# A change to a kernel

A Trainium2 kernel in raw Bass. Each change is traced through the code before it is run; then its result is given, and at the end why.

## The inputs

From the reference program:

~~~python
kernel_name = 'mk_vit_tower_postln_d1_tok_img256_r4_0890c2'
~~~

The reference program's inputs, by name, type and shape:

~~~text
x: float32 [128, 64, 64, 64]
L0_tok_ln_q_w: float32 [64]
L0_tok_ln_q_b: float32 [64]
L0_tok_Wq: float32 [64, 64]
L0_tok_ln_kv_w: float32 [64]
L0_tok_ln_kv_b: float32 [64]
L0_tok_Wkv: float32 [128, 64]
L0_tok_proj_w: float32 [64, 64]
L0_tok_proj_b: float32 [64]
L0_attn_w_qkv: float32 [64, 192]
L0_attn_w_proj: float32 [64, 64]
L0_attn_b_proj: float32 [64]
L0_attn_slopes: float32 [8]
L0_ffn_router_w: float32 [8, 64]
L0_ffn_w1: float32 [8, 64, 64]
L0_ffn_b1: float32 [8, 64]
L0_ffn_w2: float32 [8, 64, 64]
L0_ffn_b2: float32 [8, 64]
~~~

## The kernel

This version passes the check below. Parts that the changes do not touch are left out, as marked.

~~~python
from contextlib import ExitStack
import concourse.bass as bass
from concourse import mybir
ALU = mybir.AluOpType
ACT = mybir.ActivationFunctionType
AX = mybir.AxisListType.X
F32 = mybir.dt.float32
F16 = mybir.dt.float16
I32 = mybir.dt.int32
def vit_tower_kernel(nc, x, ln_q_w, ln_q_b, Wq, ln_kv_w, ln_kv_b, Wkv, proj_w, proj_b,
                     w_qkv, w_proj, b_proj, slopes, router_w, w1, b1, w2, b2, out):
    P = 128
    B, C, HH, WW = x.shape
    ST = 4
    N = ST * ST
    PX = HH * WW // 2
    HEADS = slopes.shape[0]
# ... lines 18 to 23 stand in the diff
    EPS = 1e-5
    WS = 64.0
# ... lines 26 to 28 left out
    assert (C, D, N, P) == (64, 8, 16, 128) and B % 2 == 0
    def done(i, r, lag, per, plus=0):
        if isinstance(i, int):
            return max(0, max(0, min(UNITS, 4 * i + r - lag + 1)) * per + plus)
# ... lines 33 to 41 left out
    def chain(eng, sem, base):
        n = [0]
        def link(ins):
            n[0] += 1
            ins.then_inc(sem, 1)
            eng.wait_ge(sem, base + n[0])
# ... lines 48 to 59 left out
    with ExitStack() as ctx:
        def sb(name, shape, dt=F32):
            return ctx.enter_context(nc.sbuf_tensor(name, shape, dt))
        def sem(name):
            return ctx.enter_context(nc.semaphore(name))
        ps = ctx.enter_context(nc.psum_tensor("ps", [P, 8, 512], F32))
        psf = ps[:].rearrange("p b c -> p (b c)")
        KB = ps[:, 0, :]
        CB = ps[:, 1, :]
        VB = [ps[:, 2, :], ps[:, 3, :]]
        QB = [ps[:, g, :] for g in range(4)]
        SB = ps[:, 4, :]
        B5 = ps[:, 5, :]
        B6 = ps[:, 6, :]
        B7 = ps[:, 7, :]
        B67 = ps[:, 6:8, :]
        TG = 4 * ST * 2
        sgr = SB.rearrange("p (n w) -> p n w", w=TG)
        ident = sb("ident", [P, P])
        blockmask = sb("blockmask", [P, P])
        headmask = sb("headmask", [P, SL])
        hm4 = sb("hm4", [P, 4])
        w_ckv = sb("w_ckv", [P, 3 * P])
        selk = sb("selk", [P, TG])
        selv = sb("selv", [P, TG])
        selbk = sb("selbk", [P, SL])
# ... lines 86 to 101 stand in the diff
        b1p = sb("b1p", [P, E // 2])
        b2v = sb("b2v", [P, P])
        ld2 = sem("ld2")
        with ExitStack() as early:
            def sb1(name, shape, dt=F32):
                return early.enter_context(nc.sbuf_tensor(name, shape, dt))
# ... lines 108 to 118 left out
            pos = sb1("pos", [P, 3])
            slb = sb1("slb", [P, 8])
            nsl = sb1("nsl", [P, 8])
            bprow64 = sb1("bprow64", [P, 64])
# ... lines 123 to 125 left out
            l2 = sb1("l2", [P, P])
            vs = sb1("vs", [P, 2, N * P])
            kqs = sb1("kqs", [P, ST, PX // ST])
# ... lines 129 to 131 left out
            ssq = sb1("ssq", [P, 4])
# ... lines 133 to 135 left out
            yrs = sb1("yrs", [P, N, 3])
            eps_c = sb1("eps_c", [P, 1])
            mxb = sb1("mxb", [P, SL])
            sb2 = sb1("sb2", [P, SL])
# ... lines 140 to 146 left out
            red = sb1("red", [P, P])
            qps = sb1("qps", [P, P])
            hT = sb1("hT", [P, 2, P])
# ... lines 150 to 154 left out
            VW = 4 * D + D
            vpad = sb1("vpad", [P, 2, SL * VW])
            vpl = sb1("vpl", [P, P])
            kpl = sb1("kpl", [P, P])
# ... lines 159 to 168 stand in the diff
            s_set = sem("s_set")
            s_dve0 = sem("s_dve0")
            s_act0 = sem("s_act0")
            s_pe0 = sem("s_pe0")
# ... lines 173 to 210 left out
            vk_ev = sem("vk_ev")
# ... lines 212 to 219 left out
            o_done = sem("o_done")
            oT_done = sem("oT_done")
# ... lines 222 to 229 stand in the diff
            NV = 2
            NM = 2
            def heads(ap):
                return ap.rearrange("p (m c) -> p m c", c=C)
            def row(ap, n):
                return ap.unsqueeze(0).to_broadcast([P, n])
            @block.sync
            def _(sp):
                sp.wait_ge(s_zero, 9)
                todo = [
# ... lines 240 to 245 left out
                    (bprow64[:], row(b_proj, 64)), (slb[:], row(slopes, 8)),
                ]
                for m in range(2):
                    r = slice(64 * m, 64 * m + 64)
                    todo += [
                        (pb_col[r, :], proj_b.unsqueeze(1)),
                        (w_aq[r, 64 * m:64 * m + 64], w_qkv[:, 0:64]),
# ... lines 253 to 262 stand in the diff
                    for b in range(ST):
                        sp.dma_start(xb[:, r, b * PX // ST:(b + 1) * PX // ST].rearrange("p (a w) -> p a w", w=WW),
                                     xr[r // 2, r % 2, b, bass.ds(i, 1)].rearrange("o p a w -> (o p) a w")).then_inc(
# ... lines 266 to 268 left out
                late_todo = []
                for m in range(2):
                    h = slice(64 * m, 64 * m + 64)
# ... lines 272 to 278 stand in the diff
                assert len(late_todo) == LOADS2
                for dst, src in late_todo:
                    sp.dma_start(dst, src, allow_slow_non_contiguous=True).then_inc(ld2, 16)
                with sp.Fori(1, UNITS // 4) as i:
                    for r in range(4):
                        load(i, r)
            @block.tensor
            def _(pe):
# ... lines 287 to 295 stand in the diff
                    W = 4 * D
                    def selected():
                        if there(i, r, 1):
# ... lines 299 to 301 left out
                            for b in range(ST):
                                nc.tensor.matmul(B7[b * TG:(b + 1) * TG, :], selk[:], kqs[:, b, :], start=True,
                                                 stop=False)
                            for b in range(ST):
                                mm = nc.tensor.matmul(B7[b * TG:(b + 1) * TG, :], selv[:], sqs[:, b, :],
                                                      start=False, stop=True)
                            mm.then_inc(sel_pe, 1)
# ... lines 309 to 324 left out
                    def keys(j):
# ... lines 326 to 328 left out
                        for m in range(2):
                            own = slice(m * C, (m + 1) * C)
# ... lines 331 to 333 left out
                        for m in range(2):
                            own = slice(m * C, (m + 1) * C)
                            mm = nc.tensor.matmul(CB[(1 - m) * C:(2 - m) * C, :],
                                                  w_ckv[own, m * C:(m + 1) * C], xv[own, j],
                                                  start=True, stop=True)
                        mm.then_inc(kc_pe, 1)
# ... lines 340 to 344 left out
                    def values(v):
# ... lines 346 to 348 left out
                        for d in (2 * v, 2 * v + 1):
                            for b in range(ST):
                                n = (d % 2) * ST + b
                                for m, h in ((0, 0), (1, 1), (0, 1), (1, 0)):
                                    own = slice(m * C, (m + 1) * C)
                                    mm = nc.tensor.matmul(VB[m][h * C:(h + 1) * C, n * C:(n + 1) * C],
# ... lines 355 to 357 left out
                        mm.then_inc(v_pe, 1)
                    def queries():
                        if there(i, r, -1):
                            pe.wait_ge(xs_done, done(i, r, -1, 1))
                            pe.wait_ge(vk_ev, done(i, r, 3, 2))
                            if s == 1:
                                pe.wait_ge(st_ev, pairs(i, r, 0, 2))
                            for m in range(2):
                                own = slice(m * C, (m + 1) * C)
                                mm = nc.tensor.matmul(B67[:, m, 0:P], red[own, :], w_qc[own, :], start=True, stop=True)
                            mm.then_inc(qp_pe, 1)
                    def queries_turned():
                        if there(i, r, -1):
                            pe.wait_ge(q2_done, done(i, r, -1, 1))
                            pe.wait_ge(qp_ev, done(i, r, -1, 1))
                            nc.tensor.transpose(B7[:, 0:P], q2[:], ident[:]).then_inc(tq_pe, 1)
                    def attn_qk():
                        if there(i, r, 3):
                            pe.wait_ge(hT_done, done(i, r, 3, 1))
                            nc.tensor.matmul(B6[:, 0:P], w_aq[:], hT[:, o, :], start=True, stop=True)
                            nc.tensor.matmul(B6[:, P:2 * P], w_ak[:], hT[:, o, :], start=True,
                                             stop=True).then_inc(qk_pe, 1)
                    def attn_vk():
                        if there(i, r, 3):
                            pe.wait_ge(qk_ev, done(i, r, 3, 2))
# ... lines 383 to 389 stand in the diff
                        if there(i, r, 4):
# ... lines 391 to 400 left out
                    def attend():
                        if not there(i, r, 4):
                            return
                        pe.wait_ge(lt_done, done(i, r, 5, 1))
                        pe.wait_ge(vk_ev, done(i, r, 4, 2))
                        pe.wait_ge(mask_done, done(i, r, 4, NM))
                        for jj in range(4):
                            for g in range(4):
                                at = g * 4 * VW + jj * W
                                mm = nc.tensor.matmul(B5[g * W:(g + 1) * W, 0:P], vpad[:, s, at:at + W],
                                                      sm[:, (4 * g + jj) * P:(4 * g + jj + 1) * P], start=(jj == 0),
                                                      stop=(jj == 3 and s == 0))
                        if s == 1:
                            pe.wait_ge(sb_done, pairs(i, r, -1))
                            pe.wait_ge(qd_done, pairs(i, r, -1))
                            mm = nc.tensor.matmul(B5[:, 0:P], sblk[:], qdm[:], start=False, stop=True)
                        mm.then_inc(o_done, 1)
                    def aggregated():
                        if there(i, r, 2):
                            pe.wait_ge(agg_done, done(i, r, 2, 1))
                            pe.wait_ge(qp_ev, done(i, r, -1, 1))
                            pe.wait_ge(vk_ev, done(i, r, 3, 2))
                            nc.tensor.transpose(B6[:, 0:P], aggn[:], ident[:]).then_inc(agT_pe, 1)
# ... lines 424 to 427 left out
                                             stop=True).then_inc(pj_done, 1)
# ... lines 429 to 440 stand in the diff
                    scores()
# ... lines 442 to 464 left out
            def _(act):
                nc.scalar.preload_act_table_set('natural_log_exp_and_others')
                act.wait_ge(s_dve0, 1)
# ... lines 468 to 470 left out
                nc.scalar.activation(qd_tok[:], scr[:, 2, :], ACT.Exp, scale=pos[:, 0:1]).then_inc(s_act0, 1)
                act.wait_ge(s_dve0, 2)
                def step(i, r):
                    s = r % 2
                    o = 1 - s
                    def squares(src, dst, to=None):
                        return nc.scalar.activation(src if to is None else to, src, ACT.Square, accum_out=dst)
# ... lines 478 to 482 left out
                    def values(v):
                        if there(i, r, 0):
                            act.wait_ge(v_pe, done(i, r, 1, NV, v + 1))
                            act.wait_ge(pv_ch, done(i, r, 2, ST, 2 * v + 2 - ST))
                            nc.scalar.activation(
                                vs[:, s, v * 8 * P:(v + 1) * 8 * P].rearrange("p (n m c) -> p m n c", m=2, c=C),
                                ps[:, 2:4, :].rearrange("p m (n c) -> p m n c", c=C), ACT.Copy).then_inc(vs_done, 1)
                    def gather(j):
                        if there(i, r, -1):
# ... lines 492 to 495 left out
                            nc.scalar.activation(
                                xd[:, j, :].rearrange("p (b t) -> p b t", b=ST),
                                xb[:, f, :].rearrange("p (b t d) -> p d b t", b=ST, d=ST)[:, j],
                                ACT.Copy).then_inc(xd_done, 1)
                    if there(i, r, 1):
                        act.wait_ge(sel_pe, done(i, r, 1, 1))
                        act.wait_ge(tr_pe, done(i, r, 2, 1))
                        nc.scalar.activation(ssb[:], B7, ACT.Copy).then_inc(sev_done, 1)
                    if there(i, r, 3):
# ... lines 505 to 510 left out
                        nc.scalar.activation(qT[:, o, :], B6[:, 0:P], ACT.Copy, scale=ATT_SCALE).then_inc(qk_ev, 1)
                        nc.scalar.activation(kT[:, o, :], B6[:, P:2 * P], ACT.Copy).then_inc(qk_ev, 1)
# ... lines 513 to 519 stand in the diff
                        act.wait_ge(lt_done, done(i, r, 5, 1))
                        nc.scalar.activation(
                            vpad[:, o, :].rearrange("p (m h w) -> p m h w", m=2, w=VW)[:, :, :, 0:D],
                            B67[:, :, 0:C].rearrange("p m (h d) -> p m h d", d=D), ACT.Copy).then_inc(vk_ev, 1)
                        if s == 1:
                            act.wait_ge(s_pe, pairs(i, r, -1))
# ... lines 526 to 532 stand in the diff
                        act.wait_ge(pr_done, done(i, r, 5, 1))
                        nc.scalar.activation(oT[:], B5[:, 0:P], ACT.Copy).then_inc(oT_done, 1)
                    values(0)
                    if there(i, r, -1):
                        act.wait_ge(qp_pe, done(i, r, -1, 1))
                        act.wait_ge(tq_pe, done(i, r, 0, 1))
                        nc.scalar.activation(heads(qps[:]), B67[:, :, 0:C], ACT.Copy)
# ... lines 540 to 546 stand in the diff
                    act.wait_ge(den_done, done(i, r, 2, 1))
                    act.wait_ge(newt_ch, (4 * i + r + 2) * 3)
                    act.wait_ge(qp_ev, done(i, r, -1, 1))
                    act.wait_ge(ln_sq, done(i, r, 5, 1))
                    link(nc.scalar.activation(sgr[:, 0:4, 18:19], ssq[:].unsqueeze(2), ACT.Copy))
# ... lines 552 to 577 left out
            def _(pool):
# ... lines 579 to 595 left out
                def step(i, r):
                    s = r % 2
                    o = 1 - s
                    if there(i, r, 2):
# ... lines 600 to 610 left out
                        for j in range(2):
                            pool.wait_ge(pv_ch, done(i, r, 2, ST, j - 1))
                            nc.gpsimd.tensor_tensor(pv[:, j * 4 * P:(j + 1) * 4 * P], pv[:, j * 4 * P:(j + 1) * 4 * P],
                                                    pv[:, (j + 2) * 4 * P:(j + 3) * 4 * P],
                                                    ALU.add).then_inc(pv_done, 1)
                    if there(i, r, 3):
                        pool.wait_ge(qk_ev, done(i, r, 3, 2))
                        pool.wait_ge(sc_done, done(i, r, 5, 4))
                        nc.gpsimd.tensor_tensor(
                            qm[:, o, :].rearrange("p (j c) -> p j c", c=P),
                            qT[:, o, :].unsqueeze(1).to_broadcast([P, 4, P]),
                            hm4[:].unsqueeze(2).to_broadcast([P, 4, P]), ALU.mult).then_inc(qm_done, 1)
                        pool.wait_ge(vk_ev, done(i, r, 3, 2))
                        nc.gpsimd.tensor_tensor(htok[:, o, :], htok[:, o, :], bp_row[:],
                                                ALU.add).then_inc(hb_done, 1)
                    if there(i, r, -2):
                        f = (r + 2) % 4
                        H = PX // 4
# ... lines 629 to 631 left out
                        for h in range(2):
                            ins = nc.gpsimd.tensor_tensor(xt[:, h * H:(h + 1) * H], xb[:, f, h * H:(h + 1) * H],
# ... lines 634 to 640 left out
                        nc.gpsimd.tensor_tensor(red[:], xp[:, 0, :], xp[:, 1, :], ALU.add).then_inc(xs_done, 1)
                units(pool, step)
            @block.vector
            def _(dve):
                dve.wait_ge(s_pool0, 7)
                dve.wait_ge(ld_w, 16 * LOADS)
# ... lines 647 to 656 left out
                link(V.tensor_reduce(hm4[:], headmask[:].rearrange("p (g j) -> p j g", j=4), AX, ALU.add))
# ... lines 658 to 660 left out
                link(V.tensor_copy(pos[:, 0:1], posi[:]))
                link(V.tensor_scalar(pos[:, 1:2], pos[:, 0:1], -1.0, float(P), ALU.mult, ALU.add))
                link(V.tensor_scalar(nsl[:], slb[:], -1.0, None, ALU.mult))
# ... lines 664 to 670 stand in the diff
                for j, g_at in ((0, 0), (1, 2), (2, 2)):
                    link(V.tensor_tensor(rows[:, j, :], rows[:, j, :], lnb[:, g_at, :], ALU.mult))
                    link(V.tensor_reduce(col[:, 2:3], rows[:, j, :], AX, ALU.add))
                    link(V.tensor_scalar(col[:, 3:4], col[:, 2:3], -1.0 / C, None, ALU.mult))
                    link(V.tensor_scalar(rows[:, j, :], rows[:, j, :], col[:, 3:4], None, ALU.add))
# ... lines 676 to 680 left out
                link(V.scalar_tensor_tensor(w_ckv[:, 0:P], blockmask[:], -1.0 / C, ident[:], ALU.mult, ALU.add))
                for m in range(2):
                    h = slice(m * C, (m + 1) * C)
# ... lines 684 to 694 stand in the diff
                    link(V.tensor_scalar(w_qc[h, 0:C], ps[h, 0, m * C:(m + 1) * C], 1.0 / N, None, ALU.mult))
                for j, dst in ((1, w_ckv[:, 2 * P:3 * P]), (2, w_ckv[:, P:2 * P]), (3, w_pj[:])):
# ... lines 697 to 705 stand in the diff
                    def keys(j):
                        if there(i, r, 0):
# ... lines 708 to 711 left out
                            V.tensor_tensor(kqs[:, j, :].rearrange("p (t d) -> p t d", d=ST),
# ... lines 713 to 715 left out
                    def mask(f):
                        if there(i, r, 4):
# ... lines 718 to 720 left out
                            V.tensor_tensor(sm[:, f * 1024:(f + 1) * 1024].rearrange("p (h c) -> p h c", c=P),
                                            ps[:, 2 * f:2 * f + 2, :].rearrange("p g (h c) -> p (g h) c", c=P),
                                            decay[:], ALU.mult).then_inc(mask_done, 1)
                    if there(i, r, 3):
                        dve.wait_ge(pj_done, done(i, r, 3, 1))
# ... lines 726 to 732 stand in the diff
                        dve.wait_ge(h1_done, done(i, r, 6, 1))
                        dve.wait_ge(hb_done, done(i, r, 5, 1))
# ... lines 735 to 745 stand in the diff
                    mask(1)
                    keys(0)
                    if there(i, r, 2):
                        dve.wait_ge(pv_done, done(i, r, 2, 2))
                        V.tensor_reduce(agg[:], pv[:, 0:8 * P].rearrange("p (n c) -> p c n", c=P), AX,
                                        ALU.add).then_inc(agg_ch, 1)
                        dve.wait_ge(agg_ch, done(i, r, 2, 1))
                        dve.wait_ge(agT_pe, done(i, r, 3, 1))
                        V.tensor_tensor(aggn[:].rearrange("p (j d) -> p j d", d=D),
                                        agg[:].rearrange("p (j d) -> p j d", d=D),
                                        rden[:].unsqueeze(2).to_broadcast([P, SL, D]), ALU.mult).then_inc(agg_done, 1)
# ... lines 757 to 764 left out
                    if there(i, r, -1):
                        dve.wait_ge(tq_pe, done(i, r, 0, 1))
                        for m in range(2):
                            ins = V.tensor_scalar(q2[:, m * C:(m + 1) * C], qps[:, m * C:(m + 1) * C],
                                                  yrs[:, 2 + m, 2:3], None, ALU.mult)
                        ins.then_inc(q2_done, 1)
# ... lines 771 to 775 left out
                    if there(i, r, 1):
# ... lines 777 to 779 left out
                        link(V.tensor_tensor(mxb[:], sbias, mx[:], ALU.add))
                        link(V.tensor_tensor(sb2[:], sbias, mxb[:], ALU.subtract))
                        V.tensor_tensor(sn, sn, sb2[:].unsqueeze(1).to_broadcast([P, N, SL]),
                                        ALU.add).then_inc(s3_done, 1)
# ... lines 784 to 791 stand in the diff
                        dve.wait_ge(s_pe, pairs(i, r, -1))
                        V.tensor_tensor(kd[:].rearrange("p (m h d) -> p m h d", m=2, d=D),
                                        kpl[:].rearrange("p (m h d) -> p m h d", m=2, d=D),
                                        kdec[:].unsqueeze(1).unsqueeze(3).to_broadcast([P, 2, HEADS, D]),
# ... lines 796 to 800 left out
                    if there(i, r, 1):
# ... lines 802 to 805 left out
                        V.tensor_reduce(den[:], sn.rearrange("p n j -> p j n"), AX, ALU.add).then_inc(den_done, 1)
# ... lines 807 to 811 left out
        NP = E // 2
        T = 8
        with ExitStack() as late:
            def sb2(name, shape, dt=F32):
                return late.enter_context(nc.sbuf_tensor(name, shape, dt))
            b2h = sb2("b2h", [P, P], F16)
            b2l = sb2("b2l", [P, P], F16)
            selj = sb2("selj", [P, E])
# ... lines 820 to 826 stand in the diff
            comb = sb2("comb", [P, T, E])
            cmb = sb2("cmb", [P, 2, 4, 64], F16)
            top = sb2("top", [P, 8, T])
            rank = sb2("rank", [P, E])
            st = sb2("st", [P, 2, 4 * P])
            tokT = sb2("tokT", [P, 4, 4 * P])
            cbT = sb2("cbT", [P, 2, 4 * P], F16)
            hid = sb2("hid", [P, 4, 2, 4 * P])
            yT = sb2("yT", [P, 4 * P])
            y = sb2("y", [P, 2, 4 * P])
            y2 = sb2("y2", [P, 4 * P])
            nst = sb2("nst", [P, 4, 8])
            yrs2 = sb2("yrs2", [P, 2, 8])
            outb = sb2("outb", [P, 2, 4 * P])
            z2 = sem("z2")
            w_ch = sem("w_ch")
            w_set = sem("w_set")
# ... lines 844 to 851 stand in the diff
            comb_done = sem("comb_done")
            tr_c = sem("tr_c")
# ... lines 854 to 867 left out
            UB = [ps[:, 0:2, :], ps[:, 2:4, :]]
            BB = [ps[:, 4, :], ps[:, 5, :]]
            YB = ps[:, 6, :]
            TB = ps[:, 7, :]
# ... lines 872 to 874 left out
            def gdone(i, r, lag, per, plus=0):
                if isinstance(i, int):
                    return max(0, max(0, min(G, 4 * i + r - lag + 1)) * per + plus)
                return i * (4 * per) + (r - lag + 1) * per + plus
            def gthere(i, r, lag):
                return not isinstance(i, int) or 0 <= 4 * i + r - lag < G
# ... lines 881 to 895 left out
            def _(pool):
                nc.gpsimd.memset(cmb[:], 0.0).then_inc(z2, 1)
# ... lines 898 to 910 stand in the diff
                        pool.wait_ge(out_done[s], 64 * (2 * i + (r - 2) // 2))
                        nc.gpsimd.tensor_tensor(
                            outb[:, s, :].rearrange("p (t c) -> p t c", c=C),
                            y[:, s, :].rearrange("p (t c) -> p t c", c=C),
# ... lines 915 to 921 stand in the diff
                        nc.gpsimd.tensor_tensor(y2[:], y[:, o, :], y[:, o, :], ALU.mult).then_inc(sq_done, 1)
                groups(pool, step)
            @block2.sync
            def _(sp):
                def store(i, s):
                    sp.wait_ge(y_done, i * 2 + (s + 1))
# ... lines 928 to 933 left out
                with sp.Fori(0, G // 2) as i:
                    store(i, 0)
                    store(i, 1)
                for s in range(2):
                    sp.wait_ge(out_done[s], G // 2 * 64)
            @block2.tensor
            def _(pe):
                pe.wait_ge(ld2, 16 * LOADS2)
# ... lines 942 to 967 stand in the diff
                        mm.then_inc(tr_c, 1)
                def up(i, r, p, ahead=0):
                    if gthere(i, r, -ahead):
                        pe.wait_ge(gelu_done, gdone(i, r, -ahead, NP, p - NP - 1))
                        if p == 0:
                            pe.wait_ge(ev_t, gdone(i, r, -ahead, 1))
                        for m in range(2):
                            h = slice(64 * m, 64 * m + 64)
                            mm = nc.tensor.matmul(UB[p % 2][:, m, :], w1p[h, p, :], tokT[h, (r + ahead) % 4, :],
                                                  start=True, stop=True)
                        mm.then_inc(up_done, 1)
# ... lines 979 to 994 left out
                def down(i, r, p, back=0):
                    if gthere(i, r, back):
                        pe.wait_ge(hc_done, gdone(i, r, back, 2 * NP, 2 * p + 2 - 2 * NP))
                        for m in range(2):
                            h = slice(64 * m, 64 * m + 64)
                            mm = nc.tensor.matmul(YB[h, :], w2p[:, p, :], hid[:, p, m, :], start=False,
                                                  stop=(p == NP - 1), skip_group_check=True)
                        mm.then_inc(dn_done, 1)
                def turn_back(i, r):
                    if gthere(i, r, 1):
                        pe.wait_ge(ev_c, gdone(i, r, -1, 1))
                        pe.wait_ge(ev_yt, gdone(i, r, 1, 1))
                        for k in range(4):
                            mm = nc.tensor.transpose(TB[:, k * P:(k + 1) * P], yT[:, k * P:(k + 1) * P], ident[:])
                        mm.then_inc(tr_y, 1)
                def step(i, r):
                    up(i, r, 1)
                    turn_tokens(i, r)
# ... lines 1013 to 1019 stand in the diff
                    up(i, r, 3)
# ... lines 1021 to 1029 left out
            def _(act):
                act.wait_ge(ld2, 16 * LOADS2)
                def tokens(i, r):
# ... lines 1033 to 1044 stand in the diff
                        act.wait_ge(comb_done, gdone(i, r, -1, 1))
                        nc.scalar.activation(top[:, 5, :], top[:, 4, :], ACT.Tanh, scale=0.5).then_inc(th_done, 1)
                def weights(i, r):
                    if gthere(i, r, -1):
                        act.wait_ge(tr_c, gdone(i, r, -1, 1))
                        nc.scalar.activation(cbT[0:64, 1 - r % 2, :], TB[0:64, :], ACT.Copy).then_inc(ev_c, 1)
                def gelu(i, r, p, ahead=0):
                    if gthere(i, r, -ahead):
                        act.wait_ge(up_done, gdone(i, r, -ahead, NP, p + 1 - NP))
                        act.wait_ge(dn_done, gdone(i, r, 1 - ahead, NP, p + 1 - NP))
                        nc.scalar.activation(hid[:, p, :, :], UB[p % 2], ACT.Gelu,
                                             bias=b1p[:, p:p + 1]).then_inc(gelu_done, 1)
                def summed(i, r):
                    if gthere(i, r, 1):
                        act.wait_ge(dn_done, gdone(i, r, 1, NP))
                        act.wait_ge(tr_y, gdone(i, r, 2, 1))
                        nc.scalar.activation(yT[:], YB, ACT.Copy, scale=0.5).then_inc(ev_yt, 1)
                def turned(i, r):
                    if gthere(i, r, 1):
                        act.wait_ge(tr_y, gdone(i, r, 1, 1))
                        act.wait_ge(y_done, gdone(i, r, 3, 1))
                        nc.scalar.activation(y[:, 1 - r % 2, :], TB, ACT.Copy).then_inc(ev_y, 1)
                def step(i, r):
                    gelu(i, r, 1)
# ... lines 1069 to 1075 stand in the diff
                    gelu(i, r, 0, 1)
                    halves(i, r)
                groups(act, step)
            @block2.vector
            def _(dve):
                V = nc.vector
                dve.wait_ge(z2, 1 + E)
                dve.wait_ge(ld2, 16 * LOADS2)
# ... lines 1084 to 1092 left out
                link(V.tensor_tensor(selj[:], selj[:], ident[:, 32 + E:32 + 2 * E], ALU.add))
                link(V.tensor_copy(ident16[:], ident[:]))
                V.tensor_copy(sel[:], selj[:].unsqueeze(2).to_broadcast([P, E, C])).then_inc(w_set, 1)
                def over_e(ap):
                    return ap.unsqueeze(2).to_broadcast([P, T, E])
                rank_b = rank[:].unsqueeze(1).to_broadcast([P, T, E])
                first, at1, second, at2, gap, half, share1, share2 = [top[:, j, :] for j in range(8)]
                def choose(i, r):
# ... lines 1101 to 1108 stand in the diff
                    link(V.tensor_tensor(ra[:], ra[:], rank_b, ALU.mult))
                    link(V.tensor_reduce(at1, ra[:], AX, ALU.max))
                    link(V.tensor_tensor(ra[:], ra[:], over_e(at1), ALU.is_equal))
                    link(V.scalar_tensor_tensor(rest[:], ra[:], -3.0e38, l, ALU.mult, ALU.add))
# ... lines 1113 to 1119 left out
                def share(i, r):
# ... lines 1121 to 1133 left out
                    V.tensor_tensor(cg[:, :, E:2 * E], comb[:], cg[:, :, 0:E],
                                    ALU.subtract).then_inc(comb_done, 1)
# ... lines 1136 to 1190 left out
~~~

## The check

Each version is built for the chip and then run in the instruction-level simulator with its race detector on. The run must end, and the outputs must be finite and agree with the reference within bounds. A version can fail by a data race, a semaphore race, a deadlock, NaN or inf, wrong values, a read of memory that it has not written, or a refusal by the build. The simulator fills memory that was never written with NaN and refuses most reads of bytes that still belong to an earlier tile.

## Change 1, to the kernel above

~~~diff
--- before.py
+++ after.py
@@ -18,6 +18,7 @@
     D = C // HEADS
     E = router_w.shape[0]
     SL = 2 * HEADS
+    CR = C + E
     UNITS = B
     TOK_SCALE = float(C) ** -0.5
     ATT_SCALE = float(D) ** -0.5
@@ -86,16 +87,16 @@
         w_qc = sb("w_qc", [P, P])
         w_pj = sb("w_pj", [P, P])
         w_aq = sb("w_aq", [P, P])
-        w_av = sb("w_av", [P, 3 * C])
+        w_av = sb("w_av", [P, 2 * C + CR])
         w_ak = sb("w_ak", [P, P])
-        w_ap = sb("w_ap", [P, P])
-        bp_row = sb("bp_row", [P, P])
+        w_ap = sb("w_ap", [P, 2 * CR])
+        bp_row = sb("bp_row", [P, 2 * CR])
         bv_col = sb("bv_col", [P, 1])
         pb_col = sb("pb_col", [P, 1])
         decay = sb("decay", [P, HEADS, P])
         kdec = sb("kdec", [P, HEADS])
         qdec = sb("qdec", [P, P])
-        h1 = sb("h1", [P, UNITS, P])
+        h1 = sb("h1", [P, UNITS, 2 * CR])
         w1p = sb("w1p", [P, E // 2, P])
         w2p = sb("w2p", [P, E // 2, C])
         rt = sb("rt", [P, 2 * E])
@@ -159,10 +160,10 @@
             kd = sb1("kd", [P, P])
             qdm = sb1("qdm", [P, P])
             sblk = sb1("sblk", [P, P])
-            htok = sb1("htok", [P, 2, P])
+            htok = sb1("htok", [P, 2, 2 * CR])
             qm = sb1("qm", [P, 2, 4 * P])
             oT = sb1("oT", [P, P])
-            lt = sb1("lt", [P, P])
+            lt = sb1("lt", [P, 2 * CR])
             ld_w = sem("ld_w")
             s_zero = sem("s_zero")
             s_pool0 = sem("s_pool0")
@@ -222,8 +223,8 @@
             pr_done = sem("pr_done")
             lt_done = sem("lt_done")
             h1_done = sem("h1_done")
-            LOADS = 26
-            LOADS2 = 2 * (4 * (E // 2) + 1 + 2)
+            LOADS = 28
+            LOADS2 = 2 * (4 * (E // 2) + 2)
             block = early.enter_context(nc.Block())
             xr = x.rearrange("(i q n) c (s a b) w -> q s b i (n c) a w", q=2, n=2, s=2, b=ST)
             NL = ST
@@ -253,10 +254,11 @@
                         (w_av[r, 0:C], w_qkv[:, 128:192]),
                         (w_av[r, C:2 * C], w_qkv[:, 64:128]),
                         (w_ak[r, 64 * m:64 * m + 64], w_qkv[:, 64:128]),
-                        (w_ap[r, 64 * m:64 * m + 64], w_proj),
+                        (w_ap[r, CR * m:CR * m + C], w_proj),
                     ]
+                    todo += [(rt[r, m * E:(m + 1) * E], router_w.rearrange("e c -> c e"))]
                 for dst, src in todo:
-                    sp.dma_start(dst, src).then_inc(ld_w, 16)
+                    sp.dma_start(dst, src, allow_slow_non_contiguous=True).then_inc(ld_w, 16)
                 assert len(todo) == LOADS
                 def load(i, r):
                     sp.wait_ge(kc_pe, done(i, r, 4, ST))
@@ -272,7 +274,6 @@
                     for p in range(E // 2):
                         late_todo += [(w1p[h, p, 0:C], w1[2 * p, :, :]), (w1p[h, p, C:P], w1[2 * p + 1, :, :]),
                                       (w2p[h, p, :], w2[2 * p + m, :, :]), (b1p[h, p:p + 1], b1[2 * p + m, :].unsqueeze(1))]
-                    late_todo += [(rt[h, m * E:(m + 1) * E], router_w.rearrange("e c -> c e"))]
                     for hl in range(2):
                         at = 32 * m + hl * E
                         late_todo += [(b2v[at:at + E, h], b2)]
@@ -287,9 +288,15 @@
                 pe.wait_ge(s_dve0, 1)
                 for j in range(4):
                     nc.tensor.transpose(ps[:, 0, j * P:(j + 1) * P], cat[:, j, :], ident[:])
+                for j in range(2):
+                    nc.tensor.transpose(ps[:, 2, j * P:(j + 1) * P], kqs[:, 0, j * P:(j + 1) * P], ident[:])
                 pe.wait_ge(s_act0, 1)
                 nc.tensor.transpose(ps[:, 1, 2 * P:3 * P], qd_tok[:], ident[:]).then_inc(s_pe0, 1)
                 pe.wait_ge(s_dve0, 2)
+                for j, t in enumerate((kqs[:, 1, 0:P], w_ckv[:, 0:P], kqs[:, 1, P:2 * P])):
+                    mm = nc.tensor.matmul(ps[:, 3, j * 2 * E:(j + 1) * 2 * E], t, rt[:], start=True, stop=True)
+                mm.then_inc(s_pe0, 1)
+                pe.wait_ge(s_dve0, 3)
                 def step(i, r):
                     s = r % 2
                     o = 1 - s
@@ -383,7 +390,7 @@
                             pe.wait_ge(sev_done, done(i, r, 1, 1))
                             for m in range(2):
                                 own = slice(m * C, (m + 1) * C)
-                                mm = nc.tensor.matmul(B67[:, m, 0:3 * C], hT[own, o, :], w_av[own, :], start=True,
+                                mm = nc.tensor.matmul(B67[:, m, 0:2 * C + CR], hT[own, o, :], w_av[own, :], start=True,
                                                       stop=True)
                             mm.then_inc(vk_pe, 1)
                     def scores():
@@ -429,12 +436,12 @@
                     def attended():
                         if there(i, r, 4):
                             pe.wait_ge(oT_done, done(i, r, 4, 1))
-                            nc.tensor.matmul(B5[:, P:2 * P], oT[:], w_ap[:], start=True, stop=True).then_inc(pr_done, 1)
+                            nc.tensor.matmul(B5[:, P:P + 2 * CR], oT[:], w_ap[:], start=True, stop=True).then_inc(pr_done, 1)
                     def state():
                         if there(i, r, 5) and s == 1:
                             pe.wait_ge(kd_done, pairs(i, r, -1))
                             pe.wait_ge(oT_done, done(i, r, 5, 1))
-                            nc.tensor.matmul(B5[:, 2 * P:3 * P], kd[:], vpl[:], start=True,
+                            nc.tensor.matmul(B5[:, 3 * P:4 * P], kd[:], vpl[:], start=True,
                                              stop=True).then_inc(s_pe, 1)
                     state()
                     selected()
@@ -513,7 +520,7 @@
                     if there(i, r, 5):
                         act.wait_ge(lt_done, done(i, r, 5, 1))
                         for m in range(2):
-                            ins = squares(lt[:, m * C:(m + 1) * C], ssq[:, m:m + 1], l2[:, m * C:(m + 1) * C])
+                            ins = squares(lt[:, m * CR:m * CR + C], ssq[:, m:m + 1], l2[:, m * C:(m + 1) * C])
                         ins.then_inc(ln_sq, 1)
                     if there(i, r, 3):
                         act.wait_ge(vk_pe, done(i, r, 3, 1))
@@ -526,7 +533,8 @@
                             act.wait_ge(kd_done, pairs(i, r, -1))
                             nc.scalar.activation(heads(vpl[:]), B67[:, :, 0:C], ACT.Copy).then_inc(st_ev, 1)
                             nc.scalar.activation(heads(kpl[:]), B67[:, :, C:2 * C], ACT.Copy).then_inc(st_ev, 1)
-                        nc.scalar.activation(heads(htok[:, o, :]), B67[:, :, 2 * C:3 * C], ACT.Copy).then_inc(vk_ev, 1)
+                        nc.scalar.activation(htok[:, o, :].rearrange("p (m c) -> p m c", c=CR),
+                                             B67[:, :, 2 * C:2 * C + CR], ACT.Copy).then_inc(vk_ev, 1)
                     centred(0)
                     if there(i, r, 4):
                         act.wait_ge(o_done, done(i, r, 4, 1))
@@ -540,7 +548,7 @@
                         for m in range(2):
                             ins = squares(B67[:, m, C:2 * C], ssq[:, 2 + m:3 + m], l2[:, m * C:(m + 1) * C])
                         ins.then_inc(qp_ev, 1)
-                        nc.scalar.activation(h1[:, bass.ds(4 * i + r + 1, 1), :], red[:].unsqueeze(1),
+                        nc.scalar.activation(h1[:, bass.ds(4 * i + r + 1, 1), 0:P], red[:].unsqueeze(1),
                                              ACT.Copy, scale=1.0 / N).then_inc(rcp_done, 1)
                     link, n = chain(act, rs_ch, (4 * i + r + 2) * 4)
                     act.wait_ge(tr_pe, done(i, r, 1, 1))
@@ -664,7 +672,7 @@
                 for m in range(2):
                     link(V.tensor_copy(scr[:, 2, m * C:(m + 1) * C].rearrange("p (h d) -> p h d", d=D),
                                        nsl[:].unsqueeze(2).to_broadcast([P, HEADS, D])))
-                    link(V.tensor_copy(bp_row[:, m * C:(m + 1) * C], bprow64[:]))
+                    link(V.tensor_copy(bp_row[:, m * CR:m * CR + C], bprow64[:]))
                 for j, b_at, dst in ((0, 1, col[:, 0:1]), (1, 3, col[:, 1:2]), (2, 3, bv_col[:])):
                     link(V.tensor_tensor(scr[:, 3, 0:C], rows[:, j, :], lnb[:, b_at, :], ALU.mult))
                     link(V.tensor_reduce(dst, scr[:, 3, 0:C], AX, ALU.add))
@@ -684,11 +692,13 @@
                     link(V.tensor_scalar(w_qc[h, C:2 * C], w_ckv[h, m * C:(m + 1) * C], 1.0 / N, None, ALU.mult))
                     link(V.tensor_copy(w_av[h, 2 * C:3 * C], w_ckv[h, m * C:(m + 1) * C]))
                 for t in (w_ap, bp_row):
-                    th = t[:].rearrange("p (m c) -> p m c", c=C)
+                    th = t[:].rearrange("p (m c) -> p m c", c=CR)[:, :, 0:C]
                     link(V.tensor_reduce(col[:, 4:6], th, AX, ALU.add))
                     link(V.tensor_scalar(col[:, 6:8], col[:, 4:6], -1.0 / C, None, ALU.mult))
                     link(V.tensor_tensor(th, th, col[:, 6:8].unsqueeze(2).to_broadcast([P, 2, C]), ALU.add))
-                V.tensor_copy(pos[:, 2:3], pos[:, 1:2]).then_inc(s_dve0, 1)
+                link(V.tensor_copy(heads(kqs[:, 0, 0:P]), w_ap[:].rearrange("p (m c) -> p m c", c=CR)[:, :, 0:C]))
+                V.tensor_copy(heads(kqs[:, 0, P:2 * P]),
+                              bp_row[:].rearrange("p (m c) -> p m c", c=CR)[:, :, 0:C]).then_inc(s_dve0, 1)
                 dve.wait_ge(s_pe0, 1)
                 for m in range(2):
                     h = slice(m * C, (m + 1) * C)
@@ -697,9 +707,18 @@
                     link(V.tensor_tensor(dst, ps[:, 0, j * P:(j + 1) * P], blockmask[:], ALU.mult))
                 link(V.tensor_scalar(w_ckv[:, P:3 * P], w_ckv[:, P:3 * P], WS, None, ALU.mult))
                 link(V.tensor_copy(qdec[:], ps[:, 1, 2 * P:3 * P]))
+                link(V.tensor_copy(kqs[:, 1, 0:2 * P], ps[:, 2, 0:2 * P]))
                 V.tensor_tensor(decay[:], decay[:], tril[:].unsqueeze(1).to_broadcast([P, HEADS, P]),
                                 ALU.mult).then_inc(s_dve0, 1)
-                dve.wait_ge(s_dve0, 2)
+                dve.wait_ge(s_pe0, 2)
+                for t, j in ((w_ap, 0), (bp_row, 2)):
+                    link(V.tensor_copy(t[:].rearrange("p (m c) -> p m c", c=CR)[:, :, C:CR],
+                                       ps[:, 3, j * 2 * E:(j + 1) * 2 * E].rearrange("p (m e) -> p m e", e=E)))
+                for m in range(2):
+                    h = slice(m * C, (m + 1) * C)
+                    ins = V.tensor_copy(w_av[h, 3 * C:2 * C + CR], ps[h, 3, (2 + m) * E:(3 + m) * E])
+                ins.then_inc(s_dve0, 1)
+                dve.wait_ge(s_dve0, 3)
                 def step(i, r):
                     s = r % 2
                     o = 1 - s
@@ -726,7 +745,7 @@
                         dve.wait_ge(vk_pe, done(i, r, 5, 1))
                         dve.wait_ge(rcp_done, done(i, r, 3, 1))
                         V.scalar_tensor_tensor(hT[:, o, :].unsqueeze(1), B6[:, P:2 * P].unsqueeze(1), pb_col[:, 0:1],
-                                               h1[:, bass.ds(4 * i + r - 3, 1), :],
+                                               h1[:, bass.ds(4 * i + r - 3, 1), 0:P],
                                                ALU.add, ALU.add).then_inc(hT_done, 1)
                     if there(i, r, 5):
                         dve.wait_ge(pr_done, done(i, r, 5, 1))
@@ -735,11 +754,11 @@
                         dve.wait_ge(ln_sq, done(i, r, 6, 1))
                         if s == 1:
                             dve.wait_ge(s_pe, pairs(i, r, -1))
-                        V.tensor_tensor(lt[:], B5[:, P:2 * P], htok[:, o, :], ALU.add).then_inc(lt_done, 1)
+                        V.tensor_tensor(lt[:], B5[:, P:P + 2 * CR], htok[:, o, :], ALU.add).then_inc(lt_done, 1)
                         if s == 1:
                             dve.wait_ge(o_done, done(i, r, 5, 1))
                             V.tensor_tensor(sblk[:].rearrange("p (j d) -> p j d", d=D),
-                                            B5[:, 2 * P:3 * P].rearrange("p (j d) -> p j d", d=D),
+                                            B5[:, 3 * P:4 * P].rearrange("p (j d) -> p j d", d=D),
                                             headmask[:].unsqueeze(2).to_broadcast([P, SL, D]),
                                             ALU.mult).then_inc(sb_done, 1)
                     mask(0)
@@ -784,8 +803,8 @@
                     keys(3)
                     if there(i, r, 5):
                         for m in range(2):
-                            ins = V.tensor_scalar(h1[:, bass.ds(4 * i + r - 5, 1), m * C:(m + 1) * C],
-                                                  lt[:, m * C:(m + 1) * C].unsqueeze(1), yrs[:, m, 2:3], None, ALU.mult)
+                            ins = V.tensor_scalar(h1[:, bass.ds(4 * i + r - 5, 1), m * CR:(m + 1) * CR],
+                                                  lt[:, m * CR:(m + 1) * CR].unsqueeze(1), yrs[:, m, 2:3], None, ALU.mult)
                         ins.then_inc(h1_done, 1)
                     if there(i, r, 3) and s == 1:
                         dve.wait_ge(st_ev, pairs(i, r, 0, 2))
@@ -820,7 +839,6 @@
             sel = sb2("sel", [P, E, C], F16)
             ident16 = sb2("ident16", [P, P], F16)
             wst = sb2("wst", [P, 2, NP])
-            lg = sb2("lg", [P, 2, T, E])
             ra = sb2("ra", [P, T, E])
             rb = sb2("rb", [P, T, E])
             rest = sb2("rest", [P, T, E])
@@ -844,8 +862,6 @@
             st_b = sem("st_b")
             tr_t = sem("tr_t")
             ev_t = sem("ev_t")
-            lg_pe = sem("lg_pe")
-            lg_done = sem("lg_done")
             rt_ch = sem("rt_ch")
             gap_done = sem("gap_done")
             th_done = sem("th_done")
@@ -898,13 +914,14 @@
                 for e in range(E):
                     nc.gpsimd.memset(rank[:, e:e + 1], float(E - e)).then_inc(z2, 1)
                 def tokens_of(i, r, ahead):
-                    return h1[:, bass.ds(i * 16 + 4 * (r + ahead), 4), :]
+                    return h1[:, bass.ds(i * 16 + 4 * (r + ahead), 4), :].rearrange(
+                        "p k (m c) -> p k m c", c=CR)[:, :, :, 0:C]
                 def step(i, r):
                     s = r % 2
                     o = 1 - s
                     if gthere(i, r, -3):
                         pool.wait_ge(tr_t, gdone(i, r, -1, 1))
-                        nc.gpsimd.tensor_copy(st[:, o, :].rearrange("p (k c) -> p k c", c=P),
+                        nc.gpsimd.tensor_copy(st[:, o, :].rearrange("p (k m c) -> p k m c", m=2, c=C),
                                               tokens_of(i, r, 3)).then_inc(st_b, 1)
                     if gthere(i, r, 2):
                         pool.wait_ge(y_ch, gdone(i, r, 2, YCH))
@@ -915,7 +932,7 @@
                             yrs2[:, s, :].unsqueeze(2).to_broadcast([P, T, C]), ALU.mult).then_inc(y_done, 1)
                     if gthere(i, r, 1):
                         pool.wait_ge(ev_y, gdone(i, r, 1, 1))
-                        yv = y[:, o, :].rearrange("p (k c) -> p k c", c=P)
+                        yv = y[:, o, :].rearrange("p (k m c) -> p k m c", m=2, c=C)
                         nc.gpsimd.tensor_tensor(yv, yv, tokens_of(i, r, -1), ALU.add).then_inc(add_done, 1)
                         pool.wait_ge(add_done, gdone(i, r, 1, 1))
                         pool.wait_ge(y_ch, gdone(i, r, 2, YCH, 1 - YCH))
@@ -942,26 +959,19 @@
                 def turn_tokens(i, r):
                     if gthere(i, r, -2):
                         pe.wait_ge(st_b, gdone(i, r, -2, 1))
-                        pe.wait_ge(lg_done, gdone(i, r, -1, 1))
+                        pe.wait_ge(ev_t, gdone(i, r, -1, 1))
                         pe.wait_ge(ev_c, gdone(i, r, 0, 1))
                         pe.wait_ge(ev_y, gdone(i, r, 2, 1))
                         for k in range(4):
                             mm = nc.tensor.transpose(TB[:, k * P:(k + 1) * P], st[:, r % 2, k * P:(k + 1) * P],
                                                      ident[:])
                         mm.then_inc(tr_t, 1)
-                def logits(i, r):
-                    if gthere(i, r, -2):
-                        pe.wait_ge(ev_t, gdone(i, r, -2, 1))
-                        for k in range(4):
-                            mm = nc.tensor.matmul(TB[:, k * 2 * E:(k + 1) * 2 * E],
-                                                  tokT[:, (r + 2) % 4, k * P:(k + 1) * P], rt[:], start=True, stop=True)
-                        mm.then_inc(lg_pe, 1)
                 def turn_weights(i, r):
                     if gthere(i, r, -1):
                         if isinstance(i, int) and 4 * i + r == -1:
                             pe.wait_ge(w_set, 1)
                         pe.wait_ge(comb_done, gdone(i, r, -1, 1))
-                        pe.wait_ge(lg_done, gdone(i, r, -2, 1))
+                        pe.wait_ge(ev_t, gdone(i, r, -2, 1))
                         for k in range(4):
                             mm = nc.tensor.matmul(TB[0:64, k * P:(k + 1) * P], cmb[:, 1 - r % 2, k, :], ident16[:],
                                                   start=True, stop=True)
@@ -1013,7 +1023,6 @@
                     spread(i, r, 0)
                     down(i, r, NP - 1, 1)
                     up(i, r, 2)
-                    logits(i, r)
                     spread(i, r, 1)
                     bias2(i, r)
                     down(i, r, 0)
@@ -1033,12 +1042,6 @@
                     if gthere(i, r, -2):
                         act.wait_ge(tr_t, gdone(i, r, -2, 1))
                         nc.scalar.activation(tokT[:, (r + 2) % 4, :], TB, ACT.Copy).then_inc(ev_t, 1)
-                def logits(i, r):
-                    if gthere(i, r, -2):
-                        act.wait_ge(lg_pe, gdone(i, r, -2, 1))
-                        act.wait_ge(comb_done, gdone(i, r, 0, 1))
-                        nc.scalar.activation(lg[:, r % 2, :, :].rearrange("p t e -> p (t e)"), TB[:, 0:T * E],
-                                             ACT.Copy).then_inc(lg_done, 1)
                 def halves(i, r):
                     if gthere(i, r, -2):
                         act.wait_ge(gap_done, gdone(i, r, -2, 1))
@@ -1069,7 +1072,6 @@
                     tokens(i, r)
                     summed(i, r)
                     gelu(i, r, 2)
-                    logits(i, r)
                     gelu(i, r, 3)
                     weights(i, r)
                     turned(i, r)
@@ -1101,8 +1103,7 @@
                     if not gthere(i, r, -2):
                         return
                     link, n = chain(dve, rt_ch, gdone(i, r, -1, RCH))
-                    l = lg[:, r % 2, :, :]
-                    dve.wait_ge(lg_done, gdone(i, r, -2, 1))
+                    l = h1[:, bass.ds(i * 16 + 4 * (r + 2), 4), :].rearrange("p k (m c) -> p (k m) c", c=CR)[:, :, C:CR]
                     dve.wait_ge(comb_done, gdone(i, r, -1, 1))
                     link(V.tensor_reduce(first, l, AX, ALU.max))
                     link(V.tensor_tensor(ra[:], l, over_e(first), ALU.is_equal))
~~~

### Trace

1. The hunks, in order:
- `CR = C + E`. The width-3C, P and 2P buffers `w_av`, `w_ap`, `bp_row`, `h1`, `htok` and `lt` widen to CR halves.
- `LOADS` 26→28 and `LOADS2` per-half term 1+2→2; the `rt` load moves to the first list.
- PE setup: two transposes into bank 2, three matmuls into bank 3, `s_pe0` reaches 2, `s_dve0` reaches 3.
- `attn_vk` gets width 2C+CR. `attended` writes B5 from P for 2·CR. `state` moves to 3P:4P.
- ACT: squares, `htok` and `h1` slices.
- DVE setup: `kqs` as scratch and fills of the new columns. DVE steps: `hT`, `lt`, `sblk`, `h1` slices.
- Second block: `lg`, `lg_pe`, `lg_done` and both `logits` are removed. `tokens_of` becomes 4-D, `turn_tokens` and `turn_weights` wait on `ev_t`, and `choose` reads `h1`.

2. Sizes. `top` and `T = 8` stand beside `E // 2` pairs with NP = 4 (`hid` has four), so E = 8, CR = 72 and 2·CR = 144. `kqs[:, b, :]` streams into all 512 columns of B7, so `kqs` is [128, 4, 512] and slices 0:256 fit.

3. Load counts. Each half adds one entry to `todo`: 26 + 2 = 28. The late list loses one per half: 2·(16+3) = 38 becomes 2·(16+2) = 36. Both asserts hold. The new source `e c -> c e` is strided, and the loop now passes the allow flag. Off-diagonal zeros of `rt` come from a memset in omitted lines; the sync queue still waits `s_zero, 9` first, as it did for the late load.

4. Setup ordering. DVE waits `ld_w`, so `rt` has landed before `s_dve0` = 1. The first `kqs` copy is linked and the second carries the increment; each fills 128 columns of `kqs[:, 0]`. PE transposes them into bank 2 before the transpose that increments `s_pe0`. TensorE matmuls complete in program order, so `s_pe0 >= 1` covers bank 2. DVE copies bank 2 to `kqs[:, 1, 0:256]`, linked, then raises `s_dve0` to 2. PE then writes bank 3 and raises `s_pe0` to 2; DVE waits 2, reads bank 3, raises `s_dve0` to 3, and PE waits 3. Could these waits form a cycle, or could two engines share a bank? Each wait names an increment strictly before it, and the accesses to banks 2 and 3 alternate.

5. Does ACT start too early, having waited only for 2? Its reader of banks 2 and 3 waits on `v_pe`, which PE raises only after 3. Pool reads `bp_row` behind `vk_ev`, which descends from `vk_pe`. After DVE's setup copies no one writes `kqs` before DVE's own step, which follows its wait for `s_pe0` 2.

6. Values. The matmul gives lhsT.T @ rt. For j=0 lhsT is the transposed centred `w_ap`, so the result is `w_ap` @ rt at columns 0:16. For j=1 it is `w_ckv[:, 0:P]`, the symmetric centring matrix, at 16:32; only P:3P of that tensor was overwritten. For j=2 it is `bp_row` @ rt at 32:48. Reads use `j*2*E` with j 0 and 2, and `(2+m)*E` = 16 or 24 for half m. All match. Three `start=True` matmuls on disjoint columns of one bank accumulate nothing, so clearing the bits loses no sum.

7. Is the logit algebra right? `lt[C:CR]` holds (attention projection + centred residual + bias) @ router, and `h1` multiplies all 72 columns by `yrs`. The old logit was the scaled 64 columns @ rt. The two are linearly equal, differing by rounding only. `ssq` still takes 64 columns (`m*CR:m*CR+C`). Removing the copy to `pos[:, 2:3]` matters only to an unseen reader; printed lines use columns 0 and 1.

8. B5: attention is 0:128, projection 128:272, state 384:512. The old state at 256:384 would have overlapped; the move clears it, and `sblk` reads 3P:4P. B67 uses 0:200 of each bank, 800 bytes. Could columns 192:200 hit live data? `vk` waits `qk_ev` for B6 and `sev_done` for the whole of B7.

9. Stale columns. `htok` gets 2×72 from ACT, `bp_row` and `w_ap` get C:CR from bank 3, and `w_av` gets 192:200 for both halves. `h1` 0:128 parks the pooled row, is read back at 0:P, and all 144 are written afterwards. No column is read unwritten.

10. Late views. `h1` strides k = 144 and m = 72, so `(k m)` merges to step 72 and l is [P, 8, 8]. Index 16i+4(r+2) stays in range, since Pool already uses +3. Pool operands [P,4,2,64] have three free dimensions, like the existing `kd` operation on DVE. No late instruction writes `h1`.

11. Bank 7. At step g: `turn_tokens(g+2)` waits `ev_t` (g+1), `ev_c` (g), `ev_y` (g-2). `turn_weights(g+1)` waits `ev_t` (g+2), `turn_back(g-1)` waits `ev_c` (g+1). First trip g=-2 needs 0 throughout. At g = G-2 there are no tokens: does `turn_weights(G-1)` overrun the read of `turned(G-4)`? It needs `comb_done` of G-1, hence `th_done`, raised by `halves` after `turned` on ACT's FIFO. That relies on `share` waiting for `th_done`, whose line is left out, though it consumes the tanh result.

12. Removed waits. Old `choose(g+2)` waited `lg_done(g+2)`, which implied PE had finished reading `cmb` for g. Can `share(g+2)` now overwrite that slot? Its `th_done` comes from `halves(g+2)`, issued after `weights(g+1)` waited `tr_c(g+1)`; so the slot is free. `top`, `ra` and `rest` are covered by `comb_done(g+1)`. `tokT` slot reuse is covered by `tr_t`, behind older `up` matmuls on PE. Every consumer of `lg_done` is replaced. No new cycle: `choose(g+2)` needs only the previous share.

13. Space: `h1` grows 64 bytes per unit and the rest by about 350 bytes; many buffers are unseen, so no total can be formed.

14. Weighing. No printed line gives a fault. The riskiest access is the reuse of `cmb` after the logits waits go, closed by `act.wait_ge(tr_c, gdone(i, r, -1, 1))` ahead of `halves`. Remaining doubts are SBUF space and near-tie routing by rounding. The forecast is a pass.

Verdict before the run: it passes the check (chance of passing: 83 in 100).

### Result

The version passed the check. It also gave the right result on a Trainium2 chip.

## Why change 1 passed

A near version failed with a data race:

~~~text
PsumBankConflict: PSUM bank conflict (core 0): Activation READ(ps) and the earlier PE WRITE(ps) both use PSUM bank 7, partitions 0-31, and nothing orders them: the earlier instruction is PE instruction #15890 and engine Activation is only synchronized with PE instructions through #15886.
Prior Instruction I-6829 :  PE Matmult out=[dt.float32@ps_set+3968:[[4096, 128], [1, 128]]] in=[dt.float32@ident_set:[[128, 128], [1, 128]], dt.float32@st_set+896:[[1024, 128], [1, 128]]] start_tensor_calc=True stop_tensor_calc=True is_transpose=True tile_size=(128, 128) tile_position=(0, 0)  update:S[tr_t]++1
[cut]
~~~

From that version to this one:

~~~diff
--- before.py
+++ after.py
@@ -960,4 +960,5 @@
                     if gthere(i, r, -2):
                         pe.wait_ge(st_b, gdone(i, r, -2, 1))
+                        pe.wait_ge(ev_t, gdone(i, r, -1, 1))
                         pe.wait_ge(ev_c, gdone(i, r, 0, 1))
                         pe.wait_ge(ev_y, gdone(i, r, 2, 1))
~~~

The easiest place to break was PSUM bank 7, which `TB` reuses for every transpose. The removed `lg_done` wait also implied that ACT had copied the previous group's tokens out. This version keeps that order with `pe.wait_ge(ev_t, gdone(i, r, -1, 1))` in `turn_tokens`, the one line the near version lacks.

In the steady state the near version is still ordered. `turn_tokens` for group g+2 waits `ev_c` for group g, and ACT issues `weights` for g after `tokens` for g+1 on a strict FIFO queue. At step g = -1, however, `ev_c` and `ev_y` both ask for 0, and `st_b` speaks only of the source. Group 1's transposes can therefore overwrite bank 7 while ACT copies group 0.

The message fits. `ps_set+3968` is 7·512 + 384, and `st_set+896` is slot 1, k = 3, so the write is the last transpose of an odd group, likely group 1. #15886 is four before #15890, which fits group 0's last transpose, the one `tr_t` announces. The ACT read is likely `tokens` for group 0; the message does not print it. The deciding rule comes from the message and from the PSUM page of the Trainium skill: two engines on one bank and quadrant need an order.

The trace in hindsight. The forecast was right. Step 11 carried it, listing that `turn_tokens(g+2)` "waits `ev_t` (g+1)". Of the first trips it then ran only "First trip g=-2 needs 0 throughout", which is true, and skipped g = -1, where `ev_t` must reach 1 and alone protects bank 7.

Step 12 is false in "Every consumer of `lg_done` is replaced". Only the waits in `turn_tokens` and `turn_weights` are replaced; the one in `choose` is dropped, soundly, as it now reads `h1` from the first block.

Step 14 named `cmb` as the riskiest access; the near run points to bank 7. Steps 11 and 12 leaned on the left-out `th_done` wait in `share`. The pass settles the doubts about space and near-tie routing for the tested inputs.

To carry over. When a removed stage's semaphore also guarded a shared PSUM bank, recheck each reuse of the bank on the first trips, where the other waits still ask for 0 and cannot stand in for it.
